# A change to a kernel

A Trainium2 kernel in raw Bass. Each change is traced through the code before it is run; then its result is given, and at the end why.

## The inputs

From the reference program:

~~~python
kernel_name = 'mk_adaln_d1_jaxref_r8_aaa1b8'
~~~

The reference program's inputs, by name, type and shape:

~~~text
L0_attn_resid_pre: float32 [8, 512, 256]
L0_attn_Wq: float32 [2048, 256]
L0_attn_Wk: float32 [2048, 256]
L0_attn_Wv: float32 [2048, 256]
L0_attn_Wo: float32 [256, 2048]
L0_ffn_w_gate: float32 [256, 1024]
L0_ffn_w_up: float32 [256, 1024]
L0_ffn_w_down: float32 [1024, 256]
L0_c: float32 [8, 256]
L0_wmod: float32 [256, 1536]
~~~

## The kernel

This version passes the check below. Parts that the changes do not touch are left out, as marked.

~~~python
import math
from contextlib import ExitStack
import numpy as np
import concourse.bass as bass
from concourse import mybir
F32 = mybir.dt.float32
F32R = mybir.dt.float32r
BF16 = mybir.dt.bfloat16
F16 = mybir.dt.float16
ACT = mybir.ActivationFunctionType
ALU = mybir.AluOpType
P = 128
B, S, D = 8, 512, 256
H, DH = 16, 128
HD = H * DH
I = 1024
KT = D // P
TT = S // P
GROUP = 4
CT = I // P // GROUP
LN_EPS = 1e-5
CLIP = 1024.0
MASKED = -1e30
SA, CA, GA, SB, CB, GB = range(6)
SLOPE = [float(np.float32((2 ** (-2 ** (-(math.log2(H) - 3)))) ** (h + 1))) for h in range(H)]
AREA = {3: 0, 2: 512, 0: 896, 1: 1024}
BANKS = [[3], [2, 0], [1]]
BANK_COLS = [(0, 512), (512, 1024), (1024, 1280)]
BLOCK_ORDER = [3, 2, 0, 1]
WIDTH = {i: P * (i + 1) for i in range(TT)}
TRI = 1280
BLOCKS_DONE = [1, 3, 4]
PLACES = 13
HALF_AT = {i: 3 * i * P for i in range(TT)}
PROB_SCALE = 2.0 ** 15
def wait_alone(eng, semaphore, value):
    eng.wait_ge(semaphore, value)
    eng.nop(nofuse=True)
def split_passes(hi_l, lo_l, hi_r, lo_r):
    return [(hi_l, hi_r), (hi_l, lo_r), (lo_l, hi_r)]
RING = 6
BEHIND = 2
ROUND_SLOTS = list(range(BEHIND, H)) + list(range(BEHIND))
def next_head(h):
    return (h + 1) % H
def attended(h):
    return (h - BEHIND) % H
def slot_uses(h, first=False, last=False):
    uses = [("s", h, n) for n in range(3)]
    if not first:
        uses.append(("z", attended(h)))
    ahead = not (last and h == H - 1)
    if ahead:
        uses += [("q", next_head(h)), ("k", next_head(h))]
    if h == H - 2:
        uses += [("ln", 0), ("ln", 1)]
    return uses + ([("v", next_head(h))] if ahead else [])
PRE_USES = [("ln", 0), ("ln", 1), ("q", 0), ("k", 0), ("v", 0)] + sum([slot_uses(h, first=True) for h in range(BEHIND)], [])
USES = sum([slot_uses(h) for h in ROUND_SLOTS], [])
LAST_USES = sum([slot_uses(h, last=True) for h in range(BEHIND, H)], []) + [("z", H - 2), ("h2", 0), ("h2", 1), ("z", H - 1)]
PER_BATCH = len(USES)
assert PER_BATCH % RING == 0
PRE_USE = {u: n for n, u in enumerate(PRE_USES)}
USE = {u: n for n, u in enumerate(USES)}
LAST_USE = {u: n for n, u in enumerate(LAST_USES)}
LAST = B - 1
PRE = None
def has_hi(use):
    return use[0] not in ("ln", "h2", "s")
def ring_use(b, key):
    if b is PRE:
        return PRE_USE[key], PRE_USE[key]
    use = (LAST_USE if isinstance(b, int) else USE)[key]
    return len(PRE_USES) + use, len(PRE_USES) + b * PER_BATCH + use
def use_before(b, key):
    return len(PRE_USES) + b * PER_BATCH + USE[key] - PER_BATCH
def hi_count(b, key):
    in_pre = [u for u in PRE_USES if has_hi(u)]
    in_loop = [u for u in USES if has_hi(u)]
    if b is PRE:
        return in_pre.index(key) + 1
    here = [u for u in LAST_USES if has_hi(u)] if isinstance(b, int) else in_loop
    return len(in_pre) + b * len(in_loop) + here.index(key) + 1
def heads_before(b, h):
    if b is PRE:
        return h
    return b * H + (h if h >= BEHIND else H + h)
BASE = 16512
SBUF_END = 229344
KEPT = [("mods", 448), ("hT_hi", 4096), ("hT_lo", 4096), ("xin", 4096), ("h_full", 4096),
        ("wv_hi", 16384), ("wv_lo", 16384)]
ATTENTION = [("wq_hi", 16384), ("wq_lo", 16384), ("wk_hi", 16384), ("wk_lo", 16384), ("wo_hi", 16384), ("wo_lo", 16384),
# ... lines 93 to 95 left out
def offsets(start, sizes):
    at = {}
    for name, size in sizes:
        at[name] = start
        start += size
    return at, start
KEPT_AT, ATTENTION_FROM = offsets(BASE, KEPT)
ATTENTION_AT, SMALL_FROM = offsets(ATTENTION_FROM, ATTENTION)
X1_FIRST_AT = ATTENTION_AT["wq_hi"]
GATE_UP_STAGE_AT = [X1_FIRST_AT + 4096 * (1 + n) for n in range(4)]
MLP_FROM = X1_FIRST_AT + 4096
class Shelf:
    def __init__(self, nc, start):
        self.nc, self.at = nc, start
    def put(self, name, shape, dt):
        size = {F32: 4, F32R: 4, F16: 2, BF16: 2}[dt] * math.prod(shape[1:])
        t = self.nc.alloc_sbuf_tensor_at(name, shape, dt, offset=self.at)
        self.at += -(-size // 32) * 32
        return t
def attention_phase(nc, x, cT, wmod, wqT, wkT, wvT, woT, wg, wu, attn_T, mods, shared):
    with ExitStack() as ctx:
        small = Shelf(nc, SMALL_FROM)
        def at(name, shape, dt):
            return nc.alloc_sbuf_tensor_at(name, shape, dt, offset=ATTENTION_AT[name])
        def over(name, start, shape, dt=F32):
            return nc.alloc_sbuf_tensor_at(name, shape, dt, offset=start)
        def sem(name):
            return ctx.enter_context(nc.semaphore(name))
# ... lines 124 to 132 left out
        pT = [at(f"pT_{s}", [P, PLACES, P], F32R) for s in ("hi", "lo")]
        probs = at("probs", [P, TRI], F32)
        half = [at(f"half_{s}", [P, PLACES * P], F16) for s in ("hi", "lo")]
        turned = [at(f"turned_{s}", [P, PLACES, P], F16) for s in ("hi", "lo")]
        key_rel = at("key_rel", [P, S], F32)
        ident = at("ident", [P, P], F32)
# ... lines 139 to 141 left out
        x1_first = shared["x1_first"]
        stage = [over("stage_pT", ATTENTION_AT["pT_hi"], [P, 1024])[:, :], over("stage_zT", ATTENTION_AT["zT_hi"], [P, 1024])[:, :]]
        stage += [probs[:, 0:1024], over("stage_pT_lo", ATTENTION_AT["pT_lo"], [P, 1024])[:, :]]
        MOD_CHUNKS = 3
        mod_stage = [h_full, over("stage_v", ATTENTION_AT["v_hi"], [P, KT, 512]), h_full]
# ... lines 147 to 163 left out
        out_ps = [ctx.enter_context(nc.psum_tensor(f"out_ps{i}", [P, S], F32)) for i in range(KT)]
        ring = [ctx.enter_context(nc.psum_tensor(f"ring{i}", [P, 512], F32)) for i in range(RING)]
# ... lines 166 to 183 left out
        hT_ready = sem("hT_ready")
        ring_filled = sem("ring_filled")
        ring_hi = sem("ring_hi")
        ring_freed = sem("ring_freed")
# ... lines 188 to 190 left out
        probs_ready = sem("probs_ready")
        half_hi_ready = sem("half_hi_ready")
        half_lo_ready = sem("half_lo_ready")
        turned_hi_landed = sem("turned_hi_landed")
        turned_lo_landed = sem("turned_lo_landed")
        pT_hi_ready = sem("pT_hi_ready")
        pT_lo_ready = sem("pT_lo_ready")
        out_summed = sem("out_summed")
        gate_picked = sem("gate_picked")
# ... lines 200 to 204 left out
        W_ORDER = [(w, c) for w in range(3) for c in (0, 2)] + [(w, c) for w in range(3) for c in (1, 3)] \
            + [(3, c) for c in range(4)]
        FIRST = 6
        CHUNKS = len(W_ORDER)
        IN_SLOT = CHUNKS - 6
        BUFFER = [n % 3 for n in range(FIRST)] + [(n + 3) % 4 for n in range(IN_SLOT - FIRST)] \
            + [(3, 0, 1)[n % 3] for n in range(CHUNKS - IN_SLOT)]
        USED_BEFORE = [max([m for m in range(n) if BUFFER[m] == BUFFER[n]], default=None) for n in range(CHUNKS)]
        ROUND = [BUFFER[:n + 1].count(BUFFER[n]) for n in range(CHUNKS)]
        gate_up_stage = [over(f"gate_up_stage{n}", GATE_UP_STAGE_AT[n], [P, 1024])[:, :] for n in range(4)]
        gate_up_chunks = [(w, k, 1024 * m) for m, w in enumerate((wg, wu)) for k in range(KT)]
        def gate_up_chunk(n, s):
            _, k, start = gate_up_chunks[n]
            return wv[s][:, k, start:start + 1024]
        def weight_chunk(n, s):
            w, c = W_ORDER[n]
            return weights[w][1][s][:, :, :].rearrange("p a n -> p (a n)")[:, c * 1024:(c + 1) * 1024]
        def ring_as(use, like):
            bank = ring[use % RING]
            return bank[:, :].rearrange("p (t n) -> p t n", t=2) if len(like.shape) == 3 else bank[:, 0:like.shape[1]]
        def slope_scale(h):
            return 1.0 / (math.sqrt(DH) * SLOPE[h])
        def v_part(s, n):
            return v[s][:, n // 2 % 2, 2 * (n % 2):2 * (n % 2) + 2, :]
        block = ctx.enter_context(nc.Block())
        @block.sync
        def _(sp):
            sp.dma_start(c_sb[:, :, :], cT).then_inc(c_loaded, 16)
            sp.dma_start(xin[:, :, :], x[0].rearrange("(t p) d -> p t d", p=P)).then_inc(x_loaded, 16)
            for n, (w, c) in enumerate(W_ORDER):
                if USED_BEFORE[n] is not None:
                    sp.wait_ge(stage_free, USED_BEFORE[n] + 1)
                elif n >= FIRST:
# ... lines 238 to 243 left out
            def turn(s, landed):
                sp.dma_start_transpose(turned[s][:, :, :], half[s][:, :]).then_inc(landed, 16)
            def turn_probs(b, h):
                heads = heads_before(b, h)
                if not (b is PRE and h == 0):
                    wait_alone(sp, pT_hi_ready, heads)
                wait_alone(sp, half_hi_ready, heads * TT + TT)
                turn(0, turned_hi_landed)
                if not (b is PRE and h == 0):
                    wait_alone(sp, pT_lo_ready, heads)
                wait_alone(sp, half_lo_ready, heads * TT + TT)
                turn(1, turned_lo_landed)
            def store_attention(b):
                sp.wait_ge(out_taken, KT * (b + 2))
                sp.dma_start(attn_T[bass.ds(b, 1)].rearrange("o (k p) n -> p (o k) n", p=P),
                             out_T[:, :, :]).then_inc(out_T_free, 16)
# ... lines 260 to 272 left out
            for h in range(BEHIND, H):
                if h == H - 1:
                    sp.wait_ge(ring_filled, ring_use(LAST, ("k", H - 1))[1] + 1)
                    for n, (w, k, _) in enumerate(gate_up_chunks):
                        sp.dma_start(gate_up_stage[n], w[:, k * 1024:(k + 1) * 1024]).then_inc(gate_up_staged[n], 16)
                turn_probs(LAST, h)
# ... lines 279 to 281 left out
        def _(pool):
# ... lines 283 to 285 left out
            pool.memset(ident[:, :], 0.0).then_inc(constants, 1)
            for t in half:
                pool.memset(t[:, P:3 * P], 0.0)
                pool.memset(t[:, 5 * P:6 * P], 0.0)
            pool.iota(key_rel[:, :], pattern=[[1, S]], base=P - S, channel_multiplier=0,
                      allow_small_or_imprecise_dtypes=True).then_inc(constants, 1)
            pool.wait_ge(constants, 4)
            pool.affine_select(out=ident[:, :], in_=ident[:, :], compare_op=ALU.not_equal, fill=1.0, base=0,
                               pattern=[[-1, P]], channel_multiplier=1).then_inc(constants, 1)
            diag = key_rel[:, S - P:S]
            pool.affine_select(out=diag, in_=diag, compare_op=ALU.is_ge, fill=MASKED, base=0,
                               pattern=[[-1, P]], channel_multiplier=1).then_inc(constants, 1)
            def layernorm_scale(count):
                wait_alone(pool, stats_ready, count)
                pool.tensor_scalar(var_eps[:, :], mv[:, :, 1], LN_EPS, 1.0, ALU.add, ALU.mult).then_inc(norm_steps, 1)
                pool.tensor_scalar(neg_mean[:, :], mv[:, :, 0], -1.0, 1.0, ALU.mult, ALU.mult).then_inc(norm_steps, 1)
                pool.wait_ge(norm_steps, 4 * count - 2)
                pool.tensor_tensor(rstd[:, :], var_eps[:, :], minus_half[:, :], ALU.pow).then_inc(norm_steps, 1)
                pool.wait_ge(norm_steps, 4 * count - 1)
                pool.tensor_tensor(shift[:, :], neg_mean[:, :], rstd[:, :], ALU.mult).then_inc(norm_steps, 1)
                wait_alone(pool, norm_steps, 4 * count)
            def layernorm(tiles, src=xin):
                for t in tiles:
                    pool.tensor_scalar(xin[:, t, :], src[:, t, :], rstd[:, t:t + 1], shift[:, t:t + 1],
                                       ALU.mult, ALU.add).then_inc(x_normed, 1)
            def slot(b, h):
                heads = heads_before(b, h)
                for n, i in enumerate(BLOCK_ORDER):
                    if n in (0, 3):
                        wait_alone(pool, inv_ready, heads * 2 + (1 if n == 0 else 2))
                    blk = probs[:, AREA[i]:AREA[i] + WIDTH[i]]
                    pool.tensor_scalar(blk, blk, row_inv[:, n:n + 1], PROB_SCALE, ALU.mult, ALU.mult).then_inc(probs_ready, 1)
                if not (b is PRE and h == 0):
                    pool.wait_ge(turned_lo_landed, 16 * heads)
                for n, i in enumerate(BLOCK_ORDER):
                    pool.wait_ge(half_hi_ready, heads * TT + n + 1)
                    cols = slice(HALF_AT[i], HALF_AT[i] + WIDTH[i])
                    pool.tensor_tensor(half[1][:, cols], probs[:, AREA[i]:AREA[i] + WIDTH[i]], half[0][:, cols],
                                       ALU.subtract).then_inc(half_lo_ready, 1)
                if b is not LAST and h == 9:
                    layernorm_scale(b + 2)
                if b is not LAST and 10 <= h < 10 + TT:
                    layernorm([h - 10])
                if h == H - 2 and b is not LAST:
                    h_lo(b + 2)
            def h_lo(count, ks=range(KT)):
                for k in ks:
                    pool.wait_ge(hT_hi, KT * (count - 1) + k + 1)
                    pool.tensor_tensor(hT[1][:, k, :], h_full[:, k, :], hT[0][:, k, :].bitcast(F32),
                                       ALU.subtract).then_inc(hT_ready, 1)
            def gate_up_lo(n):
                pool.wait_ge(gate_up_hi, n + 1)
                pool.tensor_tensor(gate_up_chunk(n, 1), gate_up_stage[n], gate_up_chunk(n, 0).bitcast(F32), ALU.subtract)
            layernorm_scale(1)
            layernorm(range(TT))
            h_lo(1)
            for h in range(BEHIND):
                slot(PRE, h)
            with pool.Fori(0, LAST) as b:
                for h in ROUND_SLOTS:
                    slot(b, h)
            for h in range(BEHIND, H):
                slot(LAST, h)
            gate_up_lo(0)
            layernorm_scale(B + 1)
            layernorm(range(TT), x1_first)
            gate_up_lo(2)
            h_lo(B + 1, [0])
        @block.scalar
        def _(act):
            act.wait_ge(c_loaded, 16)
            act.activation(c_exp[:, :, :], c_sb[:, :, :], ACT.Exp, scale=-1.0).then_inc(c_exp_done, 1)
            def weight_hi(ns):
                for n in ns:
                    act.wait_ge(staged[BUFFER[n]], 16 * ROUND[n])
                    act.copy(weight_chunk(n, 0), stage[BUFFER[n]]).then_inc(stage_hi, 1)
            def hi(b, key, dst, scale=1.0):
                static, count = ring_use(b, key)
                act.wait_ge(ring_filled, count + 1)
                act.activation(dst, ring_as(static, dst), ACT.Copy, scale=scale).then_inc(ring_hi, 1)
            def gate_up_his(n):
                act.wait_ge(gate_up_staged[n], 16)
                act.copy(gate_up_chunk(n, 0), gate_up_stage[n]).then_inc(gate_up_hi, 1)
            def h_hi(b, kind="ln", ks=range(KT)):
                for k in ks:
                    act.wait_ge(ring_freed, ring_use(b, (kind, k))[1] + 1)
                    act.copy(hT[0][:, k, :], h_full[:, k, :]).then_inc(hT_hi, 1)
            def half_hi(b, h, n):
                heads = heads_before(b, h)
                i = BLOCK_ORDER[n]
                if n == 0 and not (b is PRE and h == 0):
                    act.wait_ge(turned_hi_landed, 16 * heads)
                act.wait_ge(probs_ready, heads * TT + n + 1)
                act.copy(half[0][:, HALF_AT[i]:HALF_AT[i] + WIDTH[i]],
                         probs[:, AREA[i]:AREA[i] + WIDTH[i]]).then_inc(half_hi_ready, 1)
            def pT_hi(heads):
                act.wait_ge(turned_hi_landed, 16 * heads)
                act.activation(pT[0][:, :, :], turned[0][:, :, :], ACT.Copy,
                               scale=1.0 / PROB_SCALE).then_inc(pT_hi_ready, 1)
            def slot(b, h):
                heads = heads_before(b, h)
                last = b is LAST
                ahead = not (last and h == H - 1)
                if b is PRE and h == 0:
                    weight_hi([IN_SLOT, IN_SLOT + 1])
                for n, i in enumerate(BLOCK_ORDER):
                    blk = probs[:, AREA[i]:AREA[i] + WIDTH[i]]
                    act.wait_ge(max_ready, heads * TT + n + 1)
                    act.activation(blk, blk, ACT.Exp, bias=neg_max[:, i:i + 1], scale=-1.0,
                                   accum_out=row_sum[:, n:n + 1]).then_inc(exp_done, 1)
                    if b is not PRE and n == 2:
                        hi(b, ("z", attended(h)), zT[0][:, :])
                if not (b is PRE and h == 0):
                    pT_hi(heads)
                if ahead:
                    hi(b, ("q", next_head(h)), qT[0][:, :], slope_scale(next_head(h)))
                half_hi(b, h, 0)
                if ahead:
                    hi(b, ("k", next_head(h)), kT[0][:, :])
                for n in range(1, TT):
                    half_hi(b, h, n)
                if b is PRE and h == 0:
                    weight_hi([IN_SLOT + 2, IN_SLOT + 3])
                if ahead:
                    hi(b, ("v", next_head(h)), v_part(0, next_head(h)))
                if h == H - 2:
                    if last:
                        pass
                    else:
                        h_hi(b)
                if b is PRE and h == 0:
                    weight_hi([IN_SLOT + 4, IN_SLOT + 5])
            weight_hi(range(0, 4))
            h_hi(PRE)
            weight_hi(range(4, IN_SLOT))
            hi(PRE, ("q", 0), qT[0][:, :], slope_scale(0))
            hi(PRE, ("k", 0), kT[0][:, :])
            hi(PRE, ("v", 0), v_part(0, 0))
            for h in range(BEHIND):
                slot(PRE, h)
            def pick_gates(b):
                act.wait_ge(out_taken, KT * (b + 1))
                act.copy(gate_now[:, :], mods[:, 2 * GA:2 * GA + 2, bass.ds(b, 1)]
                         .rearrange("p m o -> p (m o)")).then_inc(gate_picked, 1)
            def take_out(b):
                act.wait_ge(out_summed, b + 1)
                act.wait_ge(out_T_free, 16 * b + 16)
                act.wait_ge(gate_picked, b + 1)
                out = out_T_last if b is LAST else out_T
                act.activation(out[:, 0, :], out_ps[0][:, :], ACT.Copy, scale=gate_now[:, 0:1]).then_inc(out_taken, 1)
                act.activation(out[:, 1, :], out_ps[1][:, :], ACT.Copy, scale=gate_now[:, 1:2]).then_inc(out_taken, 1)
# ... lines 437 to 446 left out
            hi(LAST, ("z", H - 2), zT[0][:, :])
            pT_hi(heads_before(LAST, H))
            gate_up_his(2)
            gate_up_his(3)
# ... lines 451 to 454 left out
        def _(dve):
            dve.wait_ge(c_exp_done, 1)
            dve.tensor_scalar(c_exp[:, :, :], c_exp[:, :, :], 1.0, None, ALU.add).then_inc(c_steps, 1)
            dve.wait_ge(c_steps, 1)
            dve.reciprocal(c_exp[:, :, :], c_exp[:, :, :]).then_inc(c_steps, 1)
            dve.wait_ge(c_steps, 2)
            dve.tensor_tensor(c_silu[:, :, :], c_sb[:, :, :], c_exp[:, :, :], ALU.mult).then_inc(c_ready, 1)
            def weight_lo(ns):
                for n in ns:
                    dve.wait_ge(stage_hi, n + 1)
                    dve.tensor_tensor(weight_chunk(n, 1), stage[BUFFER[n]], weight_chunk(n, 0).bitcast(F32),
                                      ALU.subtract).then_inc(stage_free, 1)
            def statistics(count, tiles=range(TT), src=xin):
                if tiles[0] == 0:
                    dve.wait_ge(x_loaded, 16 * count)
                for t in tiles:
                    dve.bn_stats(bn[:, t, :], src[:, t, :]).then_inc(stats_steps, 1)
            def mean_and_variance(count):
                wait_alone(dve, stats_steps, TT * count)
                for t in range(TT):
                    last = dve.bn_aggr(mv[:, t, :], bn[:, t, :])
                last.then_inc(stats_ready, 1)
# ... lines 477 to 483 left out
            for k in (CA, CB):
                m = mods[:, 2 * k:2 * k + 2, 0:B]
                dve.tensor_scalar(m, m, 1.0, None, ALU.add).then_inc(mods_steps, 1)
            for n, k in enumerate((GA, GB)):
                m = mods[:, 2 * k:2 * k + 2, 0:B]
                dve.tensor_scalar(mod_sign[:, :, :], m, 0.0, 2.0, ALU.is_ge, ALU.mult).then_inc(mods_steps, 1)
                dve.scalar_tensor_tensor(out=mod_abs[:, :, :], in0=m, scalar=-1.0, in1=m, op0=ALU.mult,
                                         op1=ALU.max).then_inc(mods_steps, 1)
                dve.wait_ge(mods_steps, 4 + 4 * n)
                dve.tensor_scalar(mod_abs[:, :, :], mod_abs[:, :, :], 0.25, None, ALU.max).then_inc(mods_steps, 1)
                dve.wait_ge(mods_steps, 5 + 4 * n)
                dve.scalar_tensor_tensor(out=m, in0=mod_sign[:, :, :], scalar=-1.0, in1=mod_abs[:, :, :],
                                         op0=ALU.add, op1=ALU.mult).then_inc(mods_steps, 1)
                dve.wait_ge(mods_steps, 6 + 4 * n)
            def gate_up_lo(n):
                dve.wait_ge(gate_up_hi, n + 1)
                dve.tensor_tensor(gate_up_chunk(n, 1), gate_up_stage[n], gate_up_chunk(n, 0).bitcast(F32), ALU.subtract)
            def first_residual():
                dve.wait_ge(x_loaded, 16 * (B + 1))
                for n in range(KT):
                    static, number = ring_use(LAST, ("ln", n))
                    dve.wait_ge(ring_filled, number + 1)
                    dve.tensor_tensor(x1_first[:, 2 * n:2 * n + 2, :], ring[static % RING][:, :].rearrange("p (t d) -> p t d", t=2),
                                      xin[:, 2 * n:2 * n + 2, :], ALU.add).then_inc(ring_freed, 1)
            def modulate(b, batch, count, kind="ln", factor=CA, shift_by=SA):
                dve.tensor_copy(mod_ln[:, 0:2], mods[:, 2 * factor:2 * factor + 2, batch].rearrange("p m o -> p (m o)"))\
                   .then_inc(mod_picked, 1)
                dve.tensor_copy(mod_ln[:, 2:4], mods[:, 2 * shift_by:2 * shift_by + 2, batch].rearrange("p m o -> p (m o)"))\
                   .then_inc(mod_picked, 1)
                dve.wait_ge(mod_picked, 2 * count)
                for k in range(KT):
                    static, number = ring_use(b, (kind, k))
                    dve.wait_ge(ring_filled, number + 1)
                    dve.tensor_scalar(h_full[:, k, :], ring[static % RING][:, :], mod_ln[:, k:k + 1],
                                      mod_ln[:, 2 + k:3 + k], ALU.mult, ALU.add).then_inc(ring_freed, 1)
            def lo(b, key, parts, scale=None):
                static = ring_use(b, key)[0]
                dve.wait_ge(ring_hi, hi_count(b, key))
                if scale is None:
                    dve.tensor_tensor(parts[1], ring_as(static, parts[1]), parts[0].bitcast(F32),
                                      ALU.subtract).then_inc(ring_freed, 1)
                else:
                    dve.scalar_tensor_tensor(out=parts[1], in0=ring_as(static, parts[1]), scalar=scale,
                                             in1=parts[0].bitcast(F32), op0=ALU.mult,
                                             op1=ALU.subtract).then_inc(ring_freed, 1)
            def pT_lo(heads):
                dve.wait_ge(turned_lo_landed, 16 * heads)
                dve.tensor_scalar(pT[1][:, :, :], turned[1][:, :, :], 1.0 / PROB_SCALE, None,
                                  ALU.mult).then_inc(pT_lo_ready, 1)
            def slot(b, h):
                heads = heads_before(b, h)
                limit = CLIP / SLOPE[h]
                last = b is LAST
                ahead = not (last and h == H - 1)
                for n, (start, end) in enumerate(BANK_COLS):
                    static, number = ring_use(b, ("s", h, n))
                    if not (b is PRE and h == 0):
                        dve.wait_ge(half_lo_ready, heads * TT - TT + BLOCKS_DONE[n])
                    dve.wait_ge(ring_filled, number + 1)
                    dve.tensor_scalar(probs[:, start:end], ring[static % RING][:, 0:end - start],
                                      limit, -limit, ALU.min, ALU.max).then_inc(ring_freed, 1)
                    wait_alone(dve, ring_freed, number + 1)
                    for i in BANKS[n]:
                        blk = probs[:, AREA[i]:AREA[i] + WIDTH[i]]
                        dve.tensor_tensor_reduce(blk, blk, key_rel[:, S - WIDTH[i]:S], -SLOPE[h], 3e38,
                                                 ALU.add, ALU.min, neg_max[:, i:i + 1]).then_inc(max_ready, 1)
                if b is PRE and h == 0:
                    weight_lo([IN_SLOT, IN_SLOT + 1])
                dve.wait_ge(exp_done, heads * TT + 3)
                dve.reciprocal(row_inv[:, 0:3], row_sum[:, 0:3]).then_inc(inv_ready, 1)
                if b is not PRE:
                    lo(b, ("z", attended(h)), [t[:, :] for t in zT])
                dve.wait_ge(exp_done, heads * TT + TT)
                dve.reciprocal(row_inv[:, 3:4], row_sum[:, 3:4]).then_inc(inv_ready, 1)
                if not (b is PRE and h == 0):
                    pT_lo(heads)
                if ahead:
                    lo(b, ("q", next_head(h)), [t[:, :] for t in qT], slope_scale(next_head(h)))
                    lo(b, ("k", next_head(h)), [t[:, :] for t in kT])
                if h == H - 2 and not last:
                    dve.wait_ge(out_T_free, 16 * b + 16)
                    modulate(b, bass.ds(b + 1, 1), b + 2)
                if h == H - 2 and last:
                    first_residual()
                if h == H - 1 and last:
                    dve.wait_ge(ring_freed, ring_use(LAST, ("ln", 1))[1] + 1)
                    statistics(B + 1, src=x1_first)
                    mean_and_variance(B + 1)
                if b is PRE and h == 0:
                    weight_lo([IN_SLOT + 2, IN_SLOT + 3])
                if ahead:
                    lo(b, ("v", next_head(h)), [v_part(s, next_head(h)) for s in range(2)])
                if b is PRE and h == 0:
                    weight_lo([IN_SLOT + 4, IN_SLOT + 5])
                if 5 <= h < 5 + TT and not last:
                    statistics(b + 2, [h - 5])
                if h == 5 + TT and not last:
                    mean_and_variance(b + 2)
            modulate(PRE, slice(0, 1), 1)
            weight_lo(range(4, IN_SLOT))
            lo(PRE, ("q", 0), [t[:, :] for t in qT], slope_scale(0))
            lo(PRE, ("k", 0), [t[:, :] for t in kT])
            lo(PRE, ("v", 0), [v_part(s, 0) for s in range(2)])
            dve.wait_ge(constants, 6)
            for h in range(BEHIND):
                slot(PRE, h)
            with dve.Fori(0, LAST) as b:
                for h in ROUND_SLOTS:
                    slot(b, h)
            for h in range(BEHIND, H):
                slot(LAST, h)
            gate_up_lo(1)
            lo(LAST, ("z", H - 2), [t[:, :] for t in zT])
            pT_lo(heads_before(LAST, H))
            modulate(LAST, slice(0, 1), B + 1, "h2", CB, SB)
            gate_up_lo(3)
            lo(LAST, ("z", H - 1), [t[:, :] for t in zT])
            dve.wait_ge(hT_hi, KT * (B + 1))
            dve.tensor_tensor(hT[1][:, 1, :], h_full[:, 1, :], hT[0][:, 1, :].bitcast(F32), ALU.subtract).then_inc(hT_ready, 1)
        @block.tensor
        def _(pe):
            pe.wait_ge(constants, 5)
            for n in range(MOD_CHUNKS):
                pe.wait_ge(mod_staged[n], 16)
                if n == 0:
                    pe.wait_ge(c_ready, 1)
                w = mod_stage[n]
                for t in range(4):
                    m = 4 * n + t
                    for k in range(KT):
                        mm = pe.matmul(out_ps[0][:, m * B:(m + 1) * B], w[:, k, t * P:(t + 1) * P], c_silu[:, k, :],
                                       start=(k == 0), stop=(k == KT - 1))
                mm.then_inc(mods_summed, 1)
            def accumulate(out, terms):
                for n, (l, r) in enumerate(terms):
                    mm = pe.matmul(out, l, r, start=(n == 0), stop=(n == len(terms) - 1))
                return mm
            def claim(b, key):
                static, number = ring_use(b, key)
                if not (b is PRE and number < RING):
                    pe.wait_ge(ring_freed, number - RING + 1)
                return ring[static % RING]
            def turn_first_attention():
                pe.wait_ge(attn_loaded, 16)
                for n in range(KT):
                    bank = claim(LAST, ("ln", n))
                    for t in range(2):
                        for k in range(KT):
                            mm = pe.transpose(bank[:, t * D + k * P:t * D + (k + 1) * P],
                                              h_full[:, k, (2 * n + t) * P:(2 * n + t + 1) * P], ident[:, :])
                    mm.then_inc(ring_filled, 1)
            def turn_x(b, ln_count, kind="ln"):
                for k in range(KT):
                    bank = claim(b, (kind, k))
                    for t in range(TT):
                        if k == 0:
                            pe.wait_ge(x_normed, TT * (ln_count - 1) + t + 1)
                        mm = pe.transpose(bank[:, t * P:(t + 1) * P], xin[:, t, k * P:(k + 1) * P], ident[:, :])
                    mm.then_inc(ring_filled, 1)
            def project(b, kind, w, h):
                bank = claim(b, (kind, h))
                cols = slice(h * DH, (h + 1) * DH)
                terms = []
                for k in range(KT):
                    terms += split_passes(w[0][:, k, cols], w[1][:, k, cols], hT[0][:, k, :], hT[1][:, k, :])
                accumulate(bank[:, :], terms).then_inc(ring_filled, 1)
            def project_v(b, n):
                bank = claim(b, ("v", n))
                pair = n // 2
                cols = slice(pair * 2 * DH, (pair + 1) * 2 * DH)
                for t in range(2):
                    tile = 2 * (n % 2) + t
                    rows = slice(tile * P, (tile + 1) * P)
                    terms = []
                    for k in range(KT):
                        terms += split_passes(hT[0][:, k, rows], hT[1][:, k, rows], wv[0][:, k, cols], wv[1][:, k, cols])
                    mm = accumulate(bank[:, t * 256:(t + 1) * 256], terms)
                mm.then_inc(ring_filled, 1)
            def scores(b, h):
                number = use_before(b, ("k", h)) if h == BEHIND and b is not PRE else ring_use(b, ("k", h))[1]
                pe.wait_ge(ring_freed, number + 1)
                for n, blocks in enumerate(BANKS):
                    bank = claim(b, ("s", h, n))
                    for i in blocks:
                        rows = slice(i * P, (i + 1) * P)
                        cols = slice(AREA[i] - BANK_COLS[n][0], AREA[i] - BANK_COLS[n][0] + WIDTH[i])
                        mm = accumulate(bank[:, cols], split_passes(qT[0][:, rows], qT[1][:, rows],
                                                                    kT[0][:, 0:WIDTH[i]], kT[1][:, 0:WIDTH[i]]))
                    mm.then_inc(ring_filled, 1)
            def attend(b, h, heads):
                pe.wait_ge(pT_hi_ready, heads)
                pe.wait_ge(pT_lo_ready, heads)
                bank = claim(b, ("z", h))
                for j in range(TT):
                    at_keys = slice(4 * j, 3 * (TT - 1) + j + 1, 3)
                    vj = [t[:, (h // 2) % 2, j, (h % 2) * DH:(h % 2 + 1) * DH] for t in v]
                    for n, (l, r) in enumerate(split_passes(vj[0], vj[1], pT[0][:, at_keys, :], pT[1][:, at_keys, :])):
                        mm = pe.matmul(bank[:, j * P:S].rearrange("p (a n) -> p a n", n=P), l, r, start=(j == 0 and n == 0),
                                       stop=(j == TT - 1 and n == 2))
                mm.then_inc(ring_filled, 1)
            def project_out(b, h):
                pe.wait_ge(ring_freed, ring_use(b, ("z", h))[1] + 1)
                if h == 0:
                    pe.wait_ge(out_taken, KT * (b + 1))
                    pe.wait_ge(stage_free, CHUNKS)
                for k in range(KT):
                    cols = slice(k * P, (k + 1) * P)
                    terms = split_passes(wo[0][:, h, cols], wo[1][:, h, cols], zT[0][:, :], zT[1][:, :])
                    for n, (l, r) in enumerate(terms):
                        mm = pe.matmul(out_ps[k][:, :], l, r, start=(h == 0 and n == 0),
                                       stop=(h == H - 1 and n == 2))
                if h == H - 1:
                    mm.then_inc(out_summed, 1)
            def slot(b, h):
                scores(b, h)
                if b is not PRE:
                    attend(b, attended(h), heads_before(b, h) - BEHIND + 1)
                last = b is LAST
                if h == H - 1 and not last:
                    pe.wait_ge(hT_ready, KT * (b + 2))
                if not (last and h == H - 1):
                    project(b, "q", wq, next_head(h))
                    project(b, "k", wk, next_head(h))
                if h == H - 2 and not last:
                    turn_x(b, b + 2)
                if h == H - 2 and last:
                    turn_first_attention()
                if not (last and h == H - 1):
                    project_v(b, next_head(h))
                if b is not PRE:
                    project_out(b, attended(h))
            turn_x(PRE, 1)
            pe.wait_ge(stage_free, FIRST)
# ... lines 717 to 725 left out
            for h in range(BEHIND, H):
                slot(LAST, h)
            attend(LAST, H - 2, heads_before(LAST, H - 1))
            project_out(LAST, H - 2)
            turn_x(LAST, B + 1, "h2")
            attend(LAST, H - 1, heads_before(LAST, H))
            project_out(LAST, H - 1)
def mlp_phase(nc, x, attn_T, wd_in, out, mods, shared):
    UNITS = CT * GROUP
    with ExitStack() as ctx:
        sb = Shelf(nc, MLP_FROM).put
        def sem(name):
            return ctx.enter_context(nc.semaphore(name))
        def ps(name):
            return ctx.enter_context(nc.psum_tensor(name, [P, 512], F32))
# ... lines 741 to 777 left out
        turned = sem("mlp_turned")
# ... lines 779 to 800 left out
        def part(n, s):
            return wd[s][:, :, :].rearrange("p a n -> p (a n)")[:, n * 1024:(n + 1) * 1024]
        def unit_no(b, c, j):
            return b * UNITS + c * GROUP + j
        def turn_no(b):
            return b * 2 * KT if isinstance(b, int) and b < 2 else 2 * 2 * KT + (b - 2) * 3 * KT
# ... lines 807 to 810 left out
            def load(b, after=True):
                if after:
                    sp.wait_ge(x1_ready, KT * (b - 1))
                sp.dma_start(x2[:, :, :], x[bass.ds(b, 1)].rearrange("o (t p) d -> p (o t) d", p=P)).then_inc(x_loaded, 16)
                sp.dma_start(attn_in[:, :, :], attn_T[bass.ds(b, 1)].rearrange("o (k p) n -> p (o k) n", p=P))\
                  .then_inc(attn_loaded, 16)
            def store(b):
                sp.wait_ge(y_ready, KT * (b + 1))
                sp.dma_start(out[bass.ds(b, 1)].rearrange("o (t p) d -> p (o t) d", p=P), y_out[:, :, :]).then_inc(stored, 16)
# ... lines 820 to 831 left out
        def _(pool):
# ... lines 833 to 837 left out
            def layernorm_scale(b):
                wait_alone(pool, stats_ready, b)
                pool.tensor_scalar(var_eps[:, :], mv[:, :, 1], LN_EPS, 1.0, ALU.add, ALU.mult).then_inc(norm_steps, 1)
                pool.tensor_scalar(neg_mean[:, :], mv[:, :, 0], -1.0, 1.0, ALU.mult, ALU.mult).then_inc(norm_steps, 1)
                pool.wait_ge(norm_steps, 4 * b - 2)
                pool.tensor_tensor(rstd[:, :], var_eps[:, :], minus_half[:, :], ALU.pow).then_inc(norm_steps, 1)
                pool.wait_ge(norm_steps, 4 * b - 1)
                pool.tensor_tensor(shift[:, :], neg_mean[:, :], rstd[:, :], ALU.mult).then_inc(norm_steps, 1)
            def kept_lo(b, c):
                for j in range(GROUP):
                    pool.wait_ge(kept_hi, unit_no(b, c, j) + 1)
                    pool.tensor_tensor(kept[c][1][:, j, :], hid[c][:, j, :], kept[c][0][:, j, :].bitcast(F32),
                                       ALU.subtract).then_inc(kept_ready, 1)
            def batch(b, first=False, last=False):
                if not first:
                    kept_lo(b - 1, 1)
                if not last:
                    layernorm_scale(b + 1)
                kept_lo(b, 0)
            for n in range(2):
                pool.wait_ge(stage_hi, n + 1)
                pool.tensor_tensor(part(n, 1), stage[n], part(n, 0).bitcast(F32), ALU.subtract).then_inc(down_weights_ready, 1)
            batch(0, first=True)
            with pool.Fori(1, B - 1) as b:
# ... lines 862 to 865 left out
        def _(act):
            def weight_hi(ns):
                for n in ns:
                    act.wait_ge(staged[n], 16)
                    act.copy(part(n, 0), stage[n]).then_inc(stage_hi, 1)
            def normalize(b):
                act.wait_ge(norm_steps, 4 * b)
                for t in range(TT):
                    act.activation(x1_hat[:, t, :], x1[:, bass.ds(b - 1, 1), t, :].rearrange("p o d -> p (o d)"), ACT.Identity,
                                   bias=shift[:, t:t + 1], scale=rstd[:, t:t + 1]).then_inc(x1_normed, 1)
            def modulate(b, turn):
                act.wait_ge(mod_picked, 2 * b)
                for k in range(KT):
                    act.wait_ge(turned, turn + k + 1)
                    act.activation(h2_full[:, k, :], turn_ps[k][:, :], ACT.Identity, bias=mod_ln[:, 2 + k:3 + k],
                                   scale=mod_ln[:, k:k + 1]).then_inc(h2_full_ready, 1)
            def h_hi(b):
                for k in range(KT):
                    act.wait_ge(h2_full_ready, KT * (b - 1) + k + 1)
                    act.copy(h2T[0][:, k, :], h2_full[:, k, :]).then_inc(h2_hi, 1)
            def silu_of(b, c, j):
                act.wait_ge(unit_done, unit_no(b, c, j) + 1)
                act.activation(silu[j % 2][:, :], gate_ps[j % 2][:, :], ACT.Silu).then_inc(silu_done, 1)
            def magnitude(b, c, j):
                act.wait_ge(hid_ready, unit_no(b, c, j) + 1)
                act.activation(mag[c][:, j, :], hid[c][:, j, :], ACT.Abs).then_inc(mag_ready, 1)
            def unit(b, c, j):
                silu_of(b, c, j)
                magnitude(b, c, j)
            def kept_his(b, c):
                for j in range(GROUP):
                    act.wait_ge(kept_full, unit_no(b, c, j) + 1)
                    act.copy(kept[c][0][:, j, :], hid[c][:, j, :]).then_inc(kept_hi, 1)
            def scale_y(b, after=True):
                if after:
                    act.wait_ge(y_scaled, KT * b)
                act.copy(gate_now[:, :], mods[:, 2 * GB:2 * GB + 2, bass.ds(b, 1)].rearrange("p m o -> p (m o)"))\
                   .then_inc(gate_picked, 1)
                act.wait_ge(gate_picked, b + 1)
                act.wait_ge(down_summed, b + 1)
                for k in range(KT):
                    act.activation(y_T[:, k, :], down_ps[k][:, :], ACT.Copy, scale=gate_now[:, k:k + 1])\
                       .then_inc(y_scaled, 1)
# ... lines 909 to 946 left out
        def _(dve):
            def x1_of(b, rows):
                if isinstance(b, int) and b == 0:
                    return x1_first[:, rows, :]
                return x1[:, bass.ds(b - 1, 1), rows, :].rearrange("p o t d -> p (o t) d")
            def residual(b, turn):
                dve.wait_ge(x_loaded, 16 * b)
                for k in range(KT):
                    dve.wait_ge(turned, turn + k + 1)
                    dve.tensor_tensor(x1_of(b, slice(2 * k, 2 * k + 2)), turn_ps[k][:, :].rearrange("p (t d) -> p t d", t=2),
                                      x2[:, 2 * k:2 * k + 2, :], ALU.add).then_inc(x1_ready, 1)
            def statistics(b):
                wait_alone(dve, x1_ready, KT * b)
                for t in range(TT):
                    dve.bn_stats(bn[:, t, :], x1[:, bass.ds(b - 1, 1), t, :].rearrange("p o d -> p (o d)")).then_inc(stats_steps, 1)
                wait_alone(dve, stats_steps, TT * b)
                for t in range(TT):
                    last = dve.bn_aggr(mv[:, t, :], bn[:, t, :])
                last.then_inc(stats_ready, 1)
            def pick_mods(b, after=True):
                if after:
                    dve.wait_ge(h2_full_ready, KT * (b - 1))
                dve.tensor_copy(mod_ln[:, 0:2], mods[:, 2 * CB:2 * CB + 2, bass.ds(b, 1)].rearrange("p m o -> p (m o)"))\
                   .then_inc(mod_picked, 1)
                dve.tensor_copy(mod_ln[:, 2:4], mods[:, 2 * SB:2 * SB + 2, bass.ds(b, 1)].rearrange("p m o -> p (m o)"))\
                   .then_inc(mod_picked, 1)
            def h_lo(b):
                for k in range(KT):
                    dve.wait_ge(h2_hi, KT * (b - 1) + k + 1)
                    dve.tensor_tensor(h2T[1][:, k, :], h2_full[:, k, :], h2T[0][:, k, :].bitcast(F32),
                                      ALU.subtract).then_inc(h2_ready, 1)
            def hidden(b, c, j, reused=True):
                dve.wait_ge(silu_done, unit_no(b, c, j) + 1)
                if reused:
                    dve.wait_ge(kept_ready, unit_no(b - 1, c, j) + 1)
                dve.tensor_tensor(hid[c][:, j, :], up_ps[j % 2][:, :], silu[j % 2][:, :], ALU.mult).then_inc(hid_ready, 1)
            def compare(b, c, i):
                if i == 0:
                    dve.wait_ge(mag_ready, unit_no(b, c, GROUP))
                at, n = (0, 3, 5)[i], GROUP - 1 - i
                dve.tensor_tensor(beats[:, at:at + n, :], mag[c][:, i:i + 1, :].to_broadcast([P, n, S]),
                                  mag[c][:, i + 1:GROUP, :], ALU.is_ge).then_inc(rank_steps, 1)
            def count_wins(b, c):
                steps = 7 * (b * CT + c)
                dve.wait_ge(rank_steps, steps + 3)
                dve.tensor_tensor(wins[:, 0:2, :], beats[:, 0:4:3, :], beats[:, 1:5:3, :], ALU.add).then_inc(rank_steps, 1)
                dve.tensor_tensor(wins[:, 2:4, :], beats[:, 1:3, :], beats[:, 3:5, :], ALU.add).then_inc(rank_steps, 1)
                dve.wait_ge(rank_steps, steps + 5)
                dve.tensor_tensor(wins[:, 0:4:3, :], wins[:, 0:4:3, :], beats[:, 2:6:3, :], ALU.add).then_inc(rank_steps, 1)
                dve.tensor_tensor(wins[:, 1:3, :], wins[:, 1:3, :], beats[:, 0:6:5, :], ALU.subtract).then_inc(rank_steps, 1)
            def keep(b, c):
                dve.wait_ge(rank_steps, 7 * (b * CT + c) + 7)
                for j, (op, at) in enumerate(((ALU.is_ge, 2.0), (ALU.is_ge, 1.0), (ALU.is_le, 0.0), (ALU.is_le, 1.0))):
                    dve.scalar_tensor_tensor(out=hid[c][:, j, :], in0=wins[:, j, :], scalar=at, in1=hid[c][:, j, :],
                                             op0=op, op1=ALU.mult).then_inc(kept_full, 1)
            def rank_part(b, c, part_no):
                if part_no == 0:
                    compare(b, c, 0)
                elif part_no == 1:
                    compare(b, c, 1)
                    compare(b, c, 2)
                elif part_no == 2:
                    count_wins(b, c)
                else:
                    keep(b, c)
            def final(b, turn, stores=True):
                if stores:
                    dve.wait_ge(stored, 16 * b)
                for k in range(KT):
                    dve.wait_ge(turned, turn + k + 1)
                    dve.tensor_tensor(y_out[:, 2 * k:2 * k + 2, :], turn_ps[k][:, :].rearrange("p (t d) -> p t d", t=2),
                                      x1_of(b, slice(2 * k, 2 * k + 2)), ALU.add).then_inc(y_ready, 1)
            def batch(b, first=False, last=False, y=True, stores=True):
                turn = turn_no(b)
# ... lines 1021 to 1050 left out
        def _(pe):
            pe.wait_ge(constants, 3)
            def turn_back(src):
                for n in range(KT):
                    for t in range(2):
                        for k in range(KT):
                            mm = pe.transpose(turn_ps[n][:, t * D + k * P:t * D + (k + 1) * P],
                                              src[:, k, (2 * n + t) * P:(2 * n + t + 1) * P], ident[:, :])
                    mm.then_inc(turned, 1)
            def turn_attn(b):
                pe.wait_ge(attn_loaded, 16 * b)
                turn_back(attn_in)
            def turn_y(b):
                pe.wait_ge(y_scaled, KT * b + KT)
                turn_back(y_T)
            def turn_h(b):
                pe.wait_ge(x1_ready, KT * b)
                pe.wait_ge(x1_normed, TT * b)
                for k in range(KT):
                    for t in range(TT):
                        mm = pe.transpose(turn_ps[k][:, t * P:(t + 1) * P], x1_hat[:, t, k * P:(k + 1) * P], ident[:, :])
                    mm.then_inc(turned, 1)
            def gate_up(b, c, j, reused=True):
                if reused:
                    pe.wait_ge(hid_ready, unit_no(b, c, j) - 1)
                cols = slice((c * GROUP + j) * P, (c * GROUP + j + 1) * P)
                for m, (w, bank) in enumerate(((wg, gate_ps[j % 2]), (wu, up_ps[j % 2]))):
                    for k in range(KT):
                        if c == 0 and j == 0 and m == 0 and not (isinstance(b, int) and b == 0):
                            pe.wait_ge(h2_ready, KT * (b - 1) + k + 1)
                        for n, (l, r) in enumerate(split_passes(w[0][:, k, cols], w[1][:, k, cols],
                                                                h2T[0][:, k, :], h2T[1][:, k, :])):
                            mm = pe.matmul(bank[:, :], l, r, start=(k == 0 and n == 0), stop=(k == KT - 1 and n == 2))
                mm.then_inc(unit_done, 1)
# ... lines 1085 to 1141 left out
def build(nc, x, wqT, wkT, wvT, woT, wg, wu, wd, cT, wmod, out):
    attn_T = nc.dram_tensor("attn_T", (B, D, S), F32, kind="Internal").ap()
    with ExitStack() as ctx:
        ctx.enter_context(nc.sbuf_tensor("arena", [P, (SBUF_END - BASE) // 4], F32))
        def at(name, start, shape, dt):
            return nc.alloc_sbuf_tensor_at(name, shape, dt, offset=start)
        mods = at("mods", KEPT_AT["mods"], [P, 12, B + 1], F32)
        shared = {
# ... lines 1150 to 1154 left out
            "out_T_free": ctx.enter_context(nc.semaphore("out_T_free")),
# ... lines 1156 to 1158 left out
def kernel(**inputs):
    import concourse.bacc as bacc
    from concourse.bass_utils import run_bass_kernel_spmd as run
    def by_partition(w):
        t = w.shape[0] // P
        return w.reshape(t, P, w.shape[1]).transpose(1, 0, 2).reshape(P, t * w.shape[1])
    def grouped(w):
        return w.reshape(w.shape[0], CT, P, GROUP).transpose(0, 1, 3, 2).reshape(w.shape[0], I)
# ... lines 1167 to 1182 left out
    args = [nc.dram_tensor(k, val.shape, F32, kind="ExternalInput").ap() for k, val in arrays.items()]
    out = nc.dram_tensor("out", (B, S, D), F32, kind="ExternalOutput").ap()
# ... lines 1185 to 1188 left out
~~~

## The check

Each version is built for the chip and then run in the instruction-level simulator with its race detector on. The run must end, and the outputs must be finite and agree with the reference within bounds. A version can fail by a data race, a semaphore race, a deadlock, NaN or inf, wrong values, a read of memory that it has not written, or a refusal by the build. The simulator fills memory that was never written with NaN and refuses most reads of bytes that still belong to an earlier tile.

## Change 1, to the kernel above

~~~diff
--- before.py
+++ after.py
@@ -308,6 +308,10 @@
                 for t in tiles:
                     pool.tensor_scalar(xin[:, t, :], src[:, t, :], rstd[:, t:t + 1], shift[:, t:t + 1],
                                        ALU.mult, ALU.add).then_inc(x_normed, 1)
+            def pT_lo(heads):
+                pool.wait_ge(turned_lo_landed, 16 * heads)
+                pool.tensor_scalar(pT[1][:, :, :], turned[1][:, :, :], 1.0 / PROB_SCALE, 1.0, ALU.mult,
+                                   ALU.mult).then_inc(pT_lo_ready, 1)
             def slot(b, h):
                 heads = heads_before(b, h)
                 for n, i in enumerate(BLOCK_ORDER):
@@ -316,12 +320,7 @@
                     blk = probs[:, AREA[i]:AREA[i] + WIDTH[i]]
                     pool.tensor_scalar(blk, blk, row_inv[:, n:n + 1], PROB_SCALE, ALU.mult, ALU.mult).then_inc(probs_ready, 1)
                 if not (b is PRE and h == 0):
-                    pool.wait_ge(turned_lo_landed, 16 * heads)
-                for n, i in enumerate(BLOCK_ORDER):
-                    pool.wait_ge(half_hi_ready, heads * TT + n + 1)
-                    cols = slice(HALF_AT[i], HALF_AT[i] + WIDTH[i])
-                    pool.tensor_tensor(half[1][:, cols], probs[:, AREA[i]:AREA[i] + WIDTH[i]], half[0][:, cols],
-                                       ALU.subtract).then_inc(half_lo_ready, 1)
+                    pT_lo(heads)
                 if b is not LAST and h == 9:
                     layernorm_scale(b + 2)
                 if b is not LAST and 10 <= h < 10 + TT:
@@ -346,6 +345,7 @@
                     slot(b, h)
             for h in range(BEHIND, H):
                 slot(LAST, h)
+            pT_lo(heads_before(LAST, H))
             gate_up_lo(0)
             layernorm_scale(B + 1)
             layernorm(range(TT), x1_first)
@@ -395,8 +395,6 @@
                                    accum_out=row_sum[:, n:n + 1]).then_inc(exp_done, 1)
                     if b is not PRE and n == 2:
                         hi(b, ("z", attended(h)), zT[0][:, :])
-                if not (b is PRE and h == 0):
-                    pT_hi(heads)
                 if ahead:
                     hi(b, ("q", next_head(h)), qT[0][:, :], slope_scale(next_head(h)))
                 half_hi(b, h, 0)
@@ -408,6 +406,8 @@
                     weight_hi([IN_SLOT + 2, IN_SLOT + 3])
                 if ahead:
                     hi(b, ("v", next_head(h)), v_part(0, next_head(h)))
+                if not (b is PRE and h == 0):
+                    pT_hi(heads)
                 if h == H - 2:
                     if last:
                         pass
@@ -526,10 +526,15 @@
                     dve.scalar_tensor_tensor(out=parts[1], in0=ring_as(static, parts[1]), scalar=scale,
                                              in1=parts[0].bitcast(F32), op0=ALU.mult,
                                              op1=ALU.subtract).then_inc(ring_freed, 1)
-            def pT_lo(heads):
-                dve.wait_ge(turned_lo_landed, 16 * heads)
-                dve.tensor_scalar(pT[1][:, :, :], turned[1][:, :, :], 1.0 / PROB_SCALE, None,
-                                  ALU.mult).then_inc(pT_lo_ready, 1)
+            def half_lo(b, h):
+                heads = heads_before(b, h)
+                if not (b is PRE and h == 0):
+                    dve.wait_ge(turned_lo_landed, 16 * heads)
+                for n, i in enumerate(BLOCK_ORDER):
+                    dve.wait_ge(half_hi_ready, heads * TT + n + 1)
+                    cols = slice(HALF_AT[i], HALF_AT[i] + WIDTH[i])
+                    dve.tensor_tensor(half[1][:, cols], probs[:, AREA[i]:AREA[i] + WIDTH[i]], half[0][:, cols],
+                                      ALU.subtract).then_inc(half_lo_ready, 1)
             def slot(b, h):
                 heads = heads_before(b, h)
                 limit = CLIP / SLOPE[h]
@@ -555,11 +560,10 @@
                     lo(b, ("z", attended(h)), [t[:, :] for t in zT])
                 dve.wait_ge(exp_done, heads * TT + TT)
                 dve.reciprocal(row_inv[:, 3:4], row_sum[:, 3:4]).then_inc(inv_ready, 1)
-                if not (b is PRE and h == 0):
-                    pT_lo(heads)
                 if ahead:
                     lo(b, ("q", next_head(h)), [t[:, :] for t in qT], slope_scale(next_head(h)))
                     lo(b, ("k", next_head(h)), [t[:, :] for t in kT])
+                half_lo(b, h)
                 if h == H - 2 and not last:
                     dve.wait_ge(out_T_free, 16 * b + 16)
                     modulate(b, bass.ds(b + 1, 1), b + 2)
@@ -594,7 +598,6 @@
                 slot(LAST, h)
             gate_up_lo(1)
             lo(LAST, ("z", H - 2), [t[:, :] for t in zT])
-            pT_lo(heads_before(LAST, H))
             modulate(LAST, slice(0, 1), B + 1, "h2", CB, SB)
             gate_up_lo(3)
             lo(LAST, ("z", H - 1), [t[:, :] for t in zT])
~~~

### Trace

1. The diff, hunk by hunk.
 - Pool gains `pT_lo(heads)`: waits `turned_lo_landed`, reads `turned[1]` (F16), writes `pT[1]` (F32R), increments `pT_lo_ready`.
 - Pool `slot` drops its `half[1]` loop and its wait, and calls `pT_lo(heads)` in that place, except for PRE h=0.
 - Pool's tail gains `pT_lo(heads_before(LAST, H))` before `gate_up_lo(0)`.
 - ACT `slot` moves `pT_hi(heads)` from after the exps to after the v copy (two hunks).
 - DVE loses `pT_lo` and gains `half_lo(b, h)`: probs, `half[0]`, `half[1]`, `half_lo_ready`.
 - DVE `slot` drops `pT_lo(heads)` and calls `half_lo` after the q and k `lo`.
 - DVE's tail drops `pT_lo(heads_before(LAST, H))`, which stood after `lo(LAST, ("z", H - 2), ...)`.

2. Operands. Pool's new `tensor_scalar` has both tensors in SBUF. The Trainium skill's PSUM page bars GpSimd only from PSUM. The new form uses two immediates, 2^-15 and 1.0, so the value is unchanged. DVE `half_lo` uses probs F32 and `half[0]` F16 in SBUF, writing F16, with the same expression as before. No tensor is added and no size grows.

3. Does the moved ACT `pT_hi` close a wait cycle? In slot number `heads`, ACT now runs exps with the z copy before the last of them, q, `half_hi` 0, k, `half_hi` 1 to 3, v, `pT_hi(heads)`. `half_hi` 0 waits `turned_hi_landed, 16 * heads`, set by the transpose of the previous head. That transpose waits `pT_hi_ready` at heads-1, produced in the previous ACT slot. For heads=1: landed 16 comes from PRE h=0, whose pT wait is skipped. For heads=2: the previous transpose waits `pT_hi_ready` 1, issued at the end of slot 1. Nothing earlier in slot 2 needs `pT_hi(2)`; PE's `attend` in slot 2 waits `heads - 1` = 1. No cycle here.

4. Does v's copy, now in front of `pT_hi`, depend on it? `project_v` runs on PE after `attend` at value heads-1 and after `claim`. With seven uses per slot (s0, s1, s2, z, q, k, v), v reuses the bank of s0 of that slot, freed by the DVE clip. At h=14, ln0, ln1 and v reuse s0, s1, s2. These are freed early. No dependence on `pT_hi(heads)` appears.

5. Does DVE `half_lo` stall anything it needs? It waits `half_hi_ready` up to heads*4+4. Those need `probs_ready` from Pool, which needs `inv_ready` 2*heads+1 and +2, both issued earlier on DVE, and ACT's q and k copies, which need PE and freed banks. DVE's q and k `lo` precede `half_lo` and need only ACT's copies. ACT's `half_hi` 1 to 3 need nothing later on DVE. It closes. The wait `turned_lo_landed, 16 * heads` depends on `half_lo_ready` of the previous slot and `pT_lo_ready` at heads-1 from Pool's previous slot; Pool's `pT_lo` depends only on the previous landing. No cycle.

6. `half[1]` zero gaps: Pool memsets columns 128 to 384 and 640 to 768. `HALF_AT` gives writes at 0-128, 384-640, 768-1152 and 1152-1664, which are disjoint. The memsets precede Pool's later constants increments, and DVE waits `constants, 6`, so the transpose through `half_lo_ready` follows them.

7. Probs: DVE's next clip waits `half_lo_ready, heads * TT - TT + BLOCKS_DONE[n]`, now met by DVE itself, so the read of probs by `half_lo` is complete before the clip overwrites it.

8. Does Pool's in-slot `pT_lo(heads)` overwrite `pT[1]` while `attend` reads it? In a slot with b not PRE, the previous contents are read by `attend(b, attended(h), heads - 1)` on PE. Pool passes `wait_alone(pool, inv_ready, heads * 2 + 2)` at n=3 first. DVE issues that second reciprocal after `lo(b, ("z", attended(h)), ...)`, which waits `ring_hi`, which ACT raises after `ring_filled` of z, which is the last matmul of that `attend`. The chain holds for slot 2 (heads=2), for a middle slot (heads=40) and for slot 127. In PRE h=1 there is no earlier `attend`; the staging use of this region (`stage_pT_lo`) is read by `weight_lo` in DVE slot 0, before the reciprocal that gives `inv_ready` 4. Closed.

9. Does the tail call have the same chain? LAST=7, so `heads_before(LAST, H)` = 7*16+16 = 128. Pool finishes `slot(LAST, 15)`, where heads=127: waits `inv_ready` 255 and 256, then `pT_lo(127)`. Next it runs `pT_lo(128)`, whose only wait is `turned_lo_landed, 2048`. The contents it overwrites come from `pT_lo(127)`, and their reader is `attend(LAST, H - 2, heads_before(LAST, H - 1))`, waiting for 127, placed on PE after `slot(LAST, 15)`.

10. What leads to 2048? SP's `turn_probs(LAST, 15)` waits `pT_hi_ready` 127, `half_hi_ready` 512, `pT_lo_ready` 127 and `half_lo_ready` 512. The first and third are what `attend(LAST, 14)` itself waits on; they say it may begin, not that it is done. `half_lo_ready` 512 comes from `half_lo(LAST, 15)` on DVE, where the z `lo` already passed is for `attended(15)` = 13. `half_hi_ready` 512 comes from ACT's slot 15, whose z copy is also head 13. SP's extra wait at h=15 is on the k projection of head 15, earlier than this `attend`. Inverse sums reach Pool from DVE with head 13 only.

11. Is there any other edge from `attend(LAST, 14)` to Pool? Its completion is the `ring_filled` of ("z", 14), consumed by `hi(LAST, ("z", H - 2), ...)` on ACT and then `lo(LAST, ("z", H - 2), ...)` on DVE. In the old code `pT_lo(128)` followed that `lo` on DVE, which supplied the order. ACT's `pT_hi(128)` still stands after its z copy, so `pT[0]` is safe. On Pool nothing waits `ring_filled`, `ring_hi` or `ring_freed` before the write. So Pool's write of all of `pT[1]` and PE's read through `pT[1][:, at_keys, :]` are unordered. The transpose in between makes an actual overwrite unlikely, yet the accesses still have no edge.

12. Remaining tail: `pT_lo_ready` reaches 128 for `attend(LAST, 15)`; `gate_up_lo(0)` and the layernorm follow on Pool without needing PE's later work. No hang is seen, and the values would otherwise be the same.

13. Forecast: the in-slot swaps close through `inv_ready`, while the final `pT_lo(128)` on Pool lost the DVE order behind `lo` of z 14. The missing edge exists on every schedule, so the race detector should report `pT[1]` between Pool and PE.

Verdict before the run: it fails with a data race (chance of passing: 6 in 100).

### Result

The version failed with a data race.

~~~text
RaceCondition: Single-core race (core 0)
WRITE(pT_lo_72) without proper synchronization with prior op READ(pT_lo_72) which is PE instruction #6974, but this WRITE is only synchronized with PE instructions through #6966.
Prior Instruction I-6843 :  PE Matmult out=[dt.float32@ring0_set:[[512, 128], [1, 512]]] in=[dt.float32r@pT_lo_72_set:[[1664, 128], [384, 4], [1, 128]], dt.float32r@v_hi_69_set+1024:[[2048, 128], [1, 128]]] start_tensor_calc=False stop_tensor_calc=False tile_size=(128, 128) tile_position=(0, 0) 
Current Instruction I-1157 :  PL TensorScalarPtr wait:S[turned_lo_landed]>=2048 out=[dt.float32r@pT_lo_72_set:[[1664, 128], [1, 1664]]] in=[dt.float16@turned_lo_77_set:[[1664, 128], [1, 1664]], 0.000030517578125, 1] op0=AluOpType.mult reverse0=False op1=AluOpType.mult reverse1=False apply_transpose=False is_tensor_scalar_addr=False is_scalar_tensor_tensor=False is_tensor_tensor_scan=False negate_second_output=False  update:S[pT_lo_ready]++1
~~~

## Trying a fix

Steps 9 to 11 found this fault. I-1157 is Pool's tail `pT_lo(128)`, waiting only for `turned_lo_landed` 2048; I-6843 is a matmul of `attend(LAST, 14)` into `ring0`, PE #6974, past the synchronized #6966. The write needs that attend's `ring_filled` count, 913.

~~~diff
--- before.py
+++ after.py
@@ -346,4 +346,5 @@
             for h in range(BEHIND, H):
                 slot(LAST, h)
+            pool.wait_ge(ring_filled, ring_use(LAST, ("z", H - 2))[1] + 1)
             pT_lo(heads_before(LAST, H))
             gate_up_lo(0)
~~~

The last matmul of `attend(LAST, 14)` raises `ring_filled` to 17 + 798 + 97 + 1 = 913, so Pool's write now follows every read of `pT_lo(127)`. Only PE raises this semaphore, in its own order, so later increments follow the counted one. A deadlock is the new risk, but that attend needs `pT_lo_ready` 127, already issued, and a bank freed by `first_residual`. An unreported later race remains possible. Chance of passing: 91 in 100.

The patched version passed the check.

The run confirms that one added wait ends the report and lets the program finish with agreeing values; the patched version was not run on a chip. It cures the fault and keeps the moves of `pT_lo`, `half_lo` and `pT_hi`. What it gives up is the overlap of Pool's last `pT_lo`, and of `gate_up_lo(0)` queued behind it, with that `attend`. The in-slot calls needed no mending. "Only PE raises this semaphore" holds for the printed lines.

## Why change 1 failed

Data landing in `turned[1]` shows that the source of the write is ready. It says nothing of the last reader of the destination, so the write needs an order behind that reader, by a wait of its own or by a chain of waits such as the one through `inv_ready` in the slot. Before the change, `pT_lo(heads_before(LAST, H))` on DVE stood behind `lo(LAST, ("z", H - 2), ...)`, which gave that order.

The rule comes from the message and from the architecture page of the Trainium skill: unsynchronised engine accesses to one memory are a real hazard. On a chip the values could come out wrong, though the transpose in between probably lets PE finish first (not run).

The trace in hindsight. Steps 9 to 11 decided it, with the right head, wait and lost DVE order. Step 4, "With seven uses per slot", is false for the PRE slots: they have six, so v there takes the bank of the previous v (use 10 after use 4), and the conclusion holds. Step 5, "Pool's `pT_lo` depends only on the previous landing", is false: on Pool's queue it also follows the two `inv_ready` waits, which step 8 relies on. Step 12 on `gate_up_lo(0)` rests on left-out ACT lines. The patched version passed with no wait added in the slot, which agrees with step 8's chain.

To carry over. When a write moves to another engine, check each call site, the tail after the loop included, for the wait that ordered it behind the previous reader on the old engine; a wait met by the new data's arrival does not by itself show that the old data has been read; it does only where that arrival is ordered after the old reader.
